# A change to a kernel

A Trainium2 kernel in raw Bass. Each change is traced through the code before it is run; then its result is given, and at the end why.

## The inputs

From the reference program:

~~~python
kernel_name = 'mk_adaln_d1_jaxref_r8_8e0eb6'
~~~

The reference program's inputs, by name, type and shape:

~~~text
L0_attn_x: float32 [8, 512, 128]
L0_attn_Wq: float32 [128, 128]
L0_attn_bq: float32 [128]
L0_attn_Wk: float32 [128, 128]
L0_attn_bk: float32 [128]
L0_attn_Wv: float32 [128, 128]
L0_attn_bv: float32 [128]
L0_attn_Wo: float32 [128, 128]
L0_attn_bo: float32 [128]
L0_attn_Wpk: float32 [128, 128]
L0_attn_bpk: float32 [128]
L0_attn_Wpq: float32 [128, 128]
L0_attn_bpq: float32 [128]
L0_attn_rel_emb: float32 [128, 128]
L0_ffn_gate_w: float32 [8, 128]
L0_ffn_expert_gate: float32 [8, 352, 128]
L0_ffn_expert_up: float32 [8, 352, 128]
L0_ffn_expert_down: float32 [8, 128, 352]
L0_ffn_shared_gate: float32 [352, 128]
L0_ffn_shared_up: float32 [352, 128]
L0_ffn_shared_down: float32 [128, 352]
L0_c: float32 [8, 128]
L0_wmod: float32 [128, 768]
~~~

## The kernel

This version passes the check below. Parts that the changes do not touch are left out, as marked.

~~~python
import numpy as np
import concourse.bass as bass
from concourse import mybir
from contextlib import ExitStack
F32 = mybir.dt.float32
BF16 = mybir.dt.bfloat16
ALU = mybir.AluOpType
ACT = mybir.ActivationFunctionType
AX = mybir.AxisListType
B, T, C = 8, 512, 128
H, D = 16, 8
P = 128
NB = T // P
R = P // D
NA = P // R
SPAN = 64
E, F = 8, 352
NE = E + 1
FC = [(0, 128), (128, 128), (256, 96)]
NF = len(FC)
# ... lines 21 to 37 stand in the diff
            return ctx.enter_context(nc.sbuf_tensor(name, shape, dt))
        def sem(name):
# ... lines 40 to 49 stand in the diff
        wu_sb = sb("wu_sb", [P, NE, F])
        wd_sb = sb("wd_sb", [P, NE, NF, C])
        c_sb = sb("c_sb", [P, B])
        mod_in = sb("mod_in", [P, B])
        id_sb = sb("id_sb", [P, P])
        place_sb = sb("place_sb", [P, R])
        own_sb = sb("own_sb", [P, H])
# ... lines 57 to 64 stand in the diff
        mod_next = sb("mod_next", [P, 6])
        ends = sb("ends", [P, 2, 2 * H])
        x_in = sb("x_in", [P, T])
        xc1, rstd1, hT = sb("xc1", [P, T]), sb("rstd1", [P, T]), sb("hT", [P, T])
        xc2, rstd2, h2 = sb("xc2", [P, T]), sb("rstd2", [P, T]), sb("h2", [P, T])
        qk = sb("qk", [P, 2, T])
# ... lines 71 to 79 stand in the diff
        mx = sb("mx", [P, NB, NB])
        neg_max = sb("neg_max", [P, 2, NB])
# ... lines 82 to 89 left out
        probs_flat = probs[:, :, :, :, :].rearrange("p s i n k -> p (s i n k)")
        pT_flat = pT_sb[:, :, :, :].rearrange("p i n q -> p (i n q)")
        hid = probs_flat[:, 0:2 * NF * T].rearrange("p (u t) -> p u t", t=T)
# ... lines 93 to 99 stand in the diff
        S = ps[:, 0:4, :]
        PT0, XB, VB = 4, 6, 7
        loads, tabs, parts_out = sem("loads"), sem("tabs"), sem("parts_out")
        ones_rows, rows_set = sem("ones_rows"), sem("rows_set")
        consts = sem("consts")
        setup_pe, setup_dve, setup_act = sem("setup_pe"), sem("setup_dve"), sem("setup_act")
        rows_out = sem("rows_out")
        chain, chain_prep, chain_setup = sem("chain"), sem("chain_prep"), sem("chain_setup")
        x_loaded, res_loaded, stacked, stored = sem("x_loaded"), sem("res_loaded"), sem("stacked"), sem("stored")
        mean1, cent1, sq1s, var1, rstd1s, h1s = (sem(n) for n in ("mean1", "cent1", "sq1s", "var1", "rstd1s", "h1s"))
        mean2, cent2, sq2s, var2, rstd2s, h2s = (sem(n) for n in ("mean2", "cent2", "sq2s", "var2", "rstd2s", "h2s"))
# ... lines 111 to 124 stand in the diff
            body(B - 1, True)
        block = ctx.enter_context(nc.Block())
        @block.sync
        def _(sp):
            for dst, src in ((rel_sb[:, 0, :], rel), (rel_sb[:, 1, :], rel_rev), (cols_sb[:, :], cols),
                             (w_in[:, 3, :], wpk), (w_in[:, 4, :], wpq), (c_sb[:, :], c),
# ... lines 131 to 151 stand in the diff
                    if not isinstance(value, int):
                        sp.compute_val(value)
                n1, n_stacked, n_heads, n_qk, n_ends = waits
                sp.wait_ge(qk_parts, n1)
                sp.wait_ge(stacked, n_stacked)
                for i in range(3):
                    sp.dma_start(parts_dram[i], part[i][:, :, :]).then_inc(parts_out, 16)
# ... lines 159 to 185 stand in the diff
            sp.wait_ge(stored, 16 * B)
        @block.tensor
# ... lines 188 to 194 stand in the diff
            last.then_inc(setup_pe, 1)
# ... lines 196 to 208 stand in the diff
                mm(ps[:, VB, :], ones_c[:, :], rstd1[:, :]).then_inc(var1, 1)
            def prep_qk(n):
                pe.wait_ge(h1s, n + 1)
                mm(ps[:, XB, :], w_in[:, 0, :], hT[:, :]).then_inc(q_ps, 1)
                mm(ps[:, VB, :], w_in[:, 1, :], hT[:, :]).then_inc(k_ps, 1)
            def prep_v_ends(n):
                pe.wait_ge(qk_done, n + 1)
                for t in range(NB):
                    last = mm(ps[:, XB, t * P:(t + 1) * P], hT[:, t * P:(t + 1) * P], w_in[:, 2, :])
                last.then_inc(v_ps, 1)
                mm(ps[0:2 * H, VB, :], ends[:, 0, :], qk[:, 0, :]).then_inc(eq_ps, 1)
# ... lines 220 to 283 stand in the diff
                    pe.wait_ge(t_dve, b * (2 * H) + 2 * h + i - 1)
                elif h > 0:
# ... lines 286 to 289 left out
            def times_v(b, h, i):
# ... lines 291 to 296 left out
                for n in range(NB):
                    o = ((h % HG) * NB + i) * (D + 1)
                    last = mm(ps[:, VB, o:o + D + 1], pT_sb[:, i, n, :], v_sb[:, (i + n) % NB, h, :], n == 0, n == NB - 1)
                if i == NB - 1 and h % HG == HG - 1:
# ... lines 301 to 318 stand in the diff
                        transpose_probs(b, h - 1, 3)
# ... lines 320 to 328 left out
                mm(ps[:, PT0, :], ones_c[:, :], x1[:, :]).then_inc(mean2, 1)
                pe.wait_ge(sq2s, b + 1)
                mm(ps[:, PT0 + 1, :], ones_c[:, :], rstd2[:, :]).then_inc(var2, 1)
                pe.wait_ge(h2s, b + 1)
# ... lines 333 to 339 stand in the diff
                        if u >= 2:
                            pe.wait_ge(hid_done, b * (NE * NF) + u - 1)
                        mm(ps[0:fn, u % 2, :], wg_sb[:, e, f0:f0 + fn], h2[:, :])
                        mm(ps[0:fn, 2 + u % 2, :], wu_sb[:, e, f0:f0 + fn], h2[:, :]).then_inc(gu_ps, 1)
                def down(e):
# ... lines 345 to 353 left out
                    last.then_inc(dn_ps, 1)
                up(0)
                for e in range(NE):
                    if e + 1 < NE:
                        up(e + 1)
# ... lines 359 to 364 stand in the diff
                last.then_inc(at_ps, 1)
                pe.wait_ge(y_done, b + 1)
# ... lines 367 to 373 stand in the diff
                act.wait_ge(cent, n + 1)
                act.activation(rstd[:, :], xc[:, :], ACT.Square).then_inc(sq, 1)
                act.wait_ge(var, n + 1)
# ... lines 377 to 383 stand in the diff
            def body(b, last_batch):
                for h in range(H + 1):
                    if h < H:
                        act.wait_ge(max_done, b * H + h + 1)
                        for i in range(NB):
                            act.activation(probs[:, h % 2, i, :, :], S[:, :, i * P:(i + 1) * P], ACT.Exp,
                                           bias=neg_max[:, h % 2, i:i + 1]).then_inc(exp_done, 1)
                    if h > 0:
                        copy_probs(b, h - 1, 2)
                        copy_probs(b, h - 1, 3)
                norm(b, cent2, sq2s, var2, rstd2s, xc2, rstd2, PT0 + 1)
                act.wait_ge(gate_in, b + 1)
                act.activation(gp[:, :, :], gl[:, :, :], ACT.Exp).then_inc(gate_exp, 1)
                def silu(e):
                    for f, (f0, fn) in enumerate(FC):
# ... lines 399 to 404 left out
                for e in range(NE):
                    if e + 1 < NE:
# ... lines 407 to 432 stand in the diff
                ins.then_inc(chain_setup, 1)
                dve.wait_ge(chain_setup, done[0])
# ... lines 435 to 439 left out
            for i in (2, 5):
# ... lines 441 to 443 left out
                link(dve.scalar_tensor_tensor(mod_t[:, :, 1], g, -1.0, g, ALU.mult, ALU.max))
                link(dve.tensor_scalar(mod_t[:, :, 1], mod_t[:, :, 1], 0.25, None, ALU.max))
# ... lines 446 to 464 stand in the diff
                ins.then_inc(chain_prep, 1)
                dve.wait_ge(chain_prep, n * CHAIN_PREP + pchain[0])
            def prep_centre(n):
                pchain[0] = 0
                dve.wait_ge(mean1, n + 1)
                dve.tensor_tensor(xc1[:, :], x_in[:, :], ps[:, XB, :], ALU.subtract).then_inc(cent1, 1)
            def prep_norm(n):
                dve.wait_ge(rstd1s, n * 2 + 2)
                step(dve.tensor_tensor(xc1[:, :], xc1[:, :], rstd1[:, :], ALU.mult), n)
                dve.tensor_scalar(hT[:, :], xc1[:, :], mod_next[:, 1:2], mod_next[:, 0:1], ALU.mult, ALU.add).then_inc(h1s, 1)
            def split(parts, src, n, waits, done_sem):
                dve.wait_ge(parts_out, waits)
                for i in range(3):
                    ins = dve.tensor_copy(parts[i], src)
                    if i == 2:
                        ins.then_inc(done_sem, 1)
                        return
                    step(ins, n)
                    step(dve.tensor_tensor(src, src, parts[i], ALU.subtract), n)
            def prep_qk(n):
                dve.wait_ge(q_ps, n + 1)
                dve.tensor_scalar(qk[:, 0, :], ps[:, XB, :], cols_sb[:, 0:1], SCALE, ALU.add, ALU.mult)
                dve.wait_ge(k_ps, n + 1)
                dve.tensor_scalar(qk[:, 1, :], ps[:, VB, :], cols_sb[:, 1:2], None, ALU.add).then_inc(qk_done, 1)
            def prep_v_ends(n):
# ... lines 490 to 495 left out
                dve.tensor_copy(ends_qk[:, 0, :], ps[0:2 * H, VB, :]).then_inc(eq_done, 1)
            def prep_ends_k(n):
                dve.wait_ge(ek_ps, n + 1)
                dve.tensor_copy(ends_qk[:, 1, :], ps[0:2 * H, XB, :]).then_inc(ek_done, 1)
            def prep_split_qk(n):
                dve.wait_ge(ek_ps, n + 1)
                dve.wait_ge(qk_done, n + 1)
                split([p[:, :, :] for p in part], qk[:, :, :], n, n * 96, qk_parts)
            def prep_split_ends(n):
                dve.wait_ge(eq_done, n + 1)
# ... lines 506 to 528 stand in the diff
            def body(b, last_batch):
                count = [0]
                def link(ins):
                    count[0] += 1
                    ins.then_inc(chain, 1)
# ... lines 534 to 542 stand in the diff
                def copy_probs(h, i):
                    dve.wait_ge(t_ps, b * (H * NB) + h * NB + i + 1)
                    dve.tensor_copy(pT_sb[:, i, :, :].rearrange("p n q -> p (n q)"), ps[:, PT0 + i % 2, :]).then_inc(t_dve, 1)
                def context(g):
# ... lines 547 to 549 left out
                    for j in range(HG):
                        hs = slice((g * HG + j) * D, (g * HG + j + 1) * D)
                        last = dve.tensor_tensor(ctx_sb[:, :, hs], v[:, j * NB:(j + 1) * NB, 0:D],
                                                 rsum[:, j * NB:(j + 1) * NB].unsqueeze(2).to_broadcast([P, NB, D]), ALU.mult)
                    last.then_inc(ctx_done, 1)
                for h in range(H + 1):
# ... lines 556 to 569 stand in the diff
                dve.wait_ge(wo_ps, b + 1)
                link(dve.tensor_scalar(x1[:, :], ps[:, PT0 + 1, :], cols_sb[:, 4:5], mod_cur[:, 2:3], ALU.add, ALU.mult))
                dve.wait_ge(res_loaded, b * 16 + 16)
                dve.tensor_tensor(x1[:, :], x1[:, :], x_res[:, :], ALU.add).then_inc(x1_done, 1)
# ... lines 574 to 628 left out
                if not last_batch:
                    def first(n):
                        link(dve.tensor_copy(mod_next[:, :], mods[:, bass.ds(b + 1, 1), :].rearrange("p a i -> p (a i)")))
# ... lines 632 to 641 stand in the diff
                        hidden(e + 1)
# ... lines 643 to 650 left out
def shape_constants():
    r = np.arange(P)
    return {
# ... lines 654 to 659 stand in the diff
    import numpy as _np
    import concourse.bacc as _bacc
    from concourse.bass_utils import run_bass_kernel_spmd as _run
    a = {k: _np.asarray(v) for k, v in inputs.items()}
# ... lines 664 to 682 stand in the diff
    ins = [nc.dram_tensor("in_" + k, v.shape, F32, kind="ExternalInput").ap() for k, v in arrays.items()]
    out = nc.dram_tensor("out", [B, C, T], F32, kind="ExternalOutput").ap()
# ... lines 685 to 687 left out
~~~

## The check

Each version is built for the chip and then run in the instruction-level simulator with its race detector on. The run must end, and the outputs must be finite and agree with the reference within bounds. A version can fail by a data race, a semaphore race, a deadlock, NaN or inf, wrong values, a read of memory that it has not written, or a refusal by the build. The simulator fills memory that was never written with NaN and refuses most reads of bytes that still belong to an earlier tile. The race detector takes semaphore waits and drains, with what follows from them, as order. Queue order serves between TensorE's matmuls and transposes, except in the row-tile case below; on another engine it does not order a compute instruction's write after an earlier compute instruction's read, whatever the distance. It also counts as data races, when nothing orders them, two engines on one PSUM bank and 32-partition quadrant, reads included; two matmuls from different row tiles of one tiling mode into one bank and quadrant; and two Pool instructions in which different Q7 cores both read or both write the same 16 partitions, the cores being counted from each operand's start partition. A wait on an engine's compute instruction covers its earlier compute instructions. Most reads of SBUF or PSUM bytes last written under another tensor's name are refused, padding included.

## Change 1, to the kernel above

~~~diff
--- before.py
+++ after.py
@@ -21,17 +21,19 @@
 SCALE = float(1.0 / np.sqrt(np.float32(D * 3)))
 EPS = 1e-5
 EW = 256
-ZW = 48
+WIN = 256
+SLOTS = 4
+QUAD = 4
+CHUNKS = NB * H // QUAD
 HG = 4
-QK0, QK1 = 64, 64 + 6 * D
-LEFT0, RIGHT0 = QK0 - 6, QK1
-ROWS = QK1 + 6
-WL = {"c_mid": 240, "c_left": 64, "c_right": 64, "p_mid": 240, "p_left": 112, "p_right": 112}
-WS = {"c_mid": 16, "c_left": 64, "c_right": 144, "p_mid": 16, "p_left": 144, "p_right": 16}
-CHAIN = 48
+CONST = 64
+ROWS = CONST + 9
+TAB_V = (-48, -112)
+TAB_W = 176
+CHAIN = 96
 CHAIN_PREP = 9
-def adaln_layer(nc, x, wq, wk, wv, wo, wpk, wpq, rel, rel_rev, cols, q_cols, bv, gate_w, w_gate, w_up,
-                w_down, c, wmod, ident, place, own_head, index, out):
+def adaln_layer(nc, x, wq, wk, wv, wo, wpk, wpq, rel, rel_rev, cols, k_cols, bv, gate_w, w_gate, w_up,
+                w_down, c, wmod, ident, place, own_head, own_quad, skew_mask, index, out):
     ctx = ExitStack()
     with ctx:
         def sb(name, shape, dt=F32):
@@ -40,10 +42,11 @@
             return ctx.enter_context(nc.semaphore(name))
         parts_dram = nc.dram_tensor("parts", [3, P, 2, T], BF16, kind="Internal").ap()
         ends_dram = nc.dram_tensor("end_parts", [3, 2 * H, 2, T], BF16, kind="Internal").ap()
-        rows_dram = nc.dram_tensor("position_rows", [P, 6, EW], F32, kind="Internal")
+        skew_dram = nc.dram_tensor("c2p_windows", [H, NB, P, WIN], F32, kind="Internal")
+        rows_dram = nc.dram_tensor("position_rows", [P, 2, EW], F32, kind="Internal")
         w_in = sb("w_in", [P, 6, P])
         cols_sb = sb("cols_sb", [P, 6])
-        qcols = sb("qcols", [P, 2, H])
+        qcols = sb("qcols", [P, H])
         bv_sb = sb("bv_sb", [P, P])
         gw_sb = sb("gw_sb", [P, E])
         wg_sb = sb("wg_sb", [P, NE, F])
@@ -57,8 +60,11 @@
         index_sb = sb("index_sb", [P, E])
         ones_c = sb("ones_c", [P, P])
         eps_sb = sb("eps_sb", [P, 1])
-        wx = sb("wx", [P, 2, H, P])
-        tab = {k: sb("tab_" + k, [P, H, w]) for k, w in WL.items()}
+        own4_sb = sb("own4_sb", [P, QUAD])
+        mask_sb = sb("mask_sb", [P, P])
+        wx = sb("wx", [P, H, P])
+        tab = [sb(f"tab{side}", [P, H, TAB_W]) for side in range(2)]
+        pk_quad = sb("pk_quad", [P, QUAD, P])
         mods = sb("mods", [P, B, 6])
         mod_t = sb("mod_t", [P, B, 2])
         mod_cur = sb("mod_cur", [P, 6])
@@ -71,9 +77,11 @@
         part = [sb(f"part{i}", [P, 2, T], BF16) for i in range(3)]
         e_part = [p[0:2 * H, :, :] for p in part]
         q_rows = sb("q_rows", [ROWS, H, T], BF16)
-        k_rows = sb("k_rows", [ROWS, H, T], BF16)
+        k_rows = [sb(f"k_rows{side}", [ROWS, H, T], BF16) for side in range(2)]
+        win = sb("win", [P, SLOTS, NB, WIN])
+        raw = sb("raw", [P, 2, QUAD, P])
+        c2p = sb("c2p", [P, 2, QUAD, P])
         v_sb = sb("v_sb", [P, NB, H, D + 1])
-        q_exp = sb("q_exp", [P, NB * NA * ZW])
         k_exp = sb("k_exp", [P, T])
         probs = sb("probs", [P, 2, NB, NB, P])
         pT_sb = sb("pT_sb", [P, NB, NB, P])
@@ -93,7 +101,8 @@
         ends_qk = probs_flat[0:2 * H, 2 * NF * T:(2 * NF + 2) * T].rearrange("p (u t) -> p u t", t=T)
         sg = pT_flat[:, 0:2 * T].rearrange("p (u t) -> p u t", t=T)
         acc = pT_flat[:, 2 * T:2 * T + NB * C].rearrange("p (n c) -> p n c", n=NB)
-        ext = probs_flat[:, 0:6 * EW].rearrange("p (i w) -> p i w", i=6)
+        ext = probs_flat[:, 0:2 * EW].rearrange("p (i w) -> p i w", i=2)
+        pos = probs_flat[:, 2 * EW:2 * EW + 2 * P].rearrange("p (i s) -> p i s", i=2)
         wm_sb = probs_flat[:, 6 * EW:6 * EW + 6 * P].rearrange("p (i n) -> p i n", i=6)
         rel_sb = pT_flat[:, 0:2 * P].rearrange("p (i n) -> p i n", i=2)
         ps = ctx.enter_context(nc.psum_tensor("ps", [P, 8, T], F32))
@@ -111,14 +120,20 @@
         q_ps, k_ps, v_ps, eq_ps, ek_ps = (sem(n) for n in ("q_ps", "k_ps", "v_ps", "eq_ps", "ek_ps"))
         qk_done, v_done, eq_done, ek_done = (sem(n) for n in ("qk_done", "v_done", "eq_done", "ek_done"))
         qk_parts, e_parts = sem("qk_parts"), sem("e_parts")
-        xq_ps, xk_ps, xq_done, xk_done = (sem(n) for n in ("xq_ps", "xk_ps", "xq_done", "xk_done"))
+        xk_ps, xk_done = sem("xk_ps"), sem("xk_done")
+        raw_ps, raw_done, mask_chain, c2p_done = (sem(n) for n in ("raw_ps", "raw_done", "mask_chain", "c2p_done"))
+        c2p_out = [sem(f"c2p_out{i}") for i in range(2)]
+        win_in = [sem(f"win_in{i}") for i in range(SLOTS)]
+        win_zero, zeroed = sem("win_zero"), sem("zeroed")
         s_ps, max_done, exp_done = sem("s_ps"), sem("max_done"), sem("exp_done")
         t_ps, t_dve, t_act, pv_ps, ctx_done = (sem(n) for n in ("t_ps", "t_dve", "t_act", "pv_ps", "ctx_done"))
         ct_ps, ct_done, wo_ps, x1_done = (sem(n) for n in ("ct_ps", "ct_done", "wo_ps", "x1_done"))
         lg_ps, gate_in, gate_exp, comb_done = (sem(n) for n in ("lg_ps", "gate_in", "gate_exp", "comb_done"))
         gu_ps, silu_done, hid_done, dn_ps, acc_done = (sem(n) for n in ("gu_ps", "silu_done", "hid_done", "dn_ps", "acc_done"))
         at_ps, y_done = sem("at_ps"), sem("y_done")
-        N_STACK = 24
+        N_STACK = 30
+        def raw_chunks(e):
+            return range((e - 5) * CHUNKS // 4, (e - 4) * CHUNKS // 4)
         def batches(eng, body):
             with eng.Fori(0, B - 1) as b:
                 body(b, False)
@@ -131,21 +146,25 @@
                              (wm_sb[:, :, :].rearrange("p i n -> p (i n)"), wmod), (id_sb[:, :], ident),
                              (own_sb[:, :], own_head), (w_in[:, 0, :], wq), (w_in[:, 1, :], wk),
                              (w_in[:, 2, :], wv), (w_in[:, 5, :], wo), (place_sb[:, :], place),
-                             (qcols[:, :, :], q_cols), (bv_sb[:, :], bv.partition_broadcast(P)),
+                             (qcols[:, :], k_cols), (bv_sb[:, :], bv.partition_broadcast(P)),
+                             (own4_sb[:, :], own_quad), (mask_sb[:, :], skew_mask),
                              (gw_sb[:, :], gate_w), (index_sb[:, :], index.partition_broadcast(P)),
                              (wg_sb[:, :, :], w_gate), (wu_sb[:, :, :], w_up),
                              (wd_sb[:, :, 0, :], w_down[0:P]), (wd_sb[:, :, 1, :], w_down[P:2 * P]),
                              (wd_sb[0:F - 2 * P, :, 2, :], w_down[2 * P:F])):
                 sp.dma_start(dst, src).then_inc(loads, 16)
             sp.dma_start(x_in[:, :], x[0, :, :]).then_inc(x_loaded, 16)
+            sp.wait_ge(win_zero, 1)
+            for h in range(H):
+                sp.dma_start(skew_dram.ap()[h].rearrange("n p w -> p n w"), win[:, h % SLOTS, :, :]).then_inc(zeroed, 16)
             sp.wait_ge(setup_dve, 4)
             sp.dma_start(rows_dram.ap(), ext).then_inc(rows_out, 16)
             sp.wait_ge(rows_out, 16)
-            for i, name in enumerate(("c_mid", "c_left", "c_right", "p_mid", "p_left", "p_right")):
+            for side in range(2):
                 for h in range(H):
-                    src = bass.AP(rows_dram, h * D * 6 * EW + i * EW + WS[name],
-                                  [[6 * EW, D], [-1, R], [1, WL[name]]])
-                    sp.dma_start(tab[name][:, h, :], src).then_inc(tabs, 16)
+                    src = bass.AP(rows_dram, (h * D * 2 + side) * EW + 128 + TAB_V[side],
+                                  [[2 * EW, D], [-1, R], [1, TAB_W]])
+                    sp.dma_start(tab[side][:, h, :], src).then_inc(tabs, 16)
             def stack_rows(n):
                 waits = n + 1, n * (16 * N_STACK), n * (H * NB), n * 96 + 48, n * 96 + 96
                 for value in waits:
@@ -159,27 +178,55 @@
                 sp.wait_ge(parts_out, n_qk)
                 sp.wait_ge(s_ps, n_heads)
                 for j, (iq, ik) in enumerate(((0, 0), (0, 1), (1, 0), (1, 1), (0, 2), (2, 0))):
-                    for rows, src in ((q_rows, parts_dram[iq, :, 0, :]), (k_rows, parts_dram[ik, :, 1, :])):
-                        sp.dma_start(rows[QK0 + D * j:QK0 + D * j + D, :, :],
+                    for rows, src in ((q_rows, parts_dram[iq, :, 0, :]), (k_rows[0], parts_dram[ik, :, 1, :]),
+                                      (k_rows[1], parts_dram[ik, :, 1, :])):
+                        sp.dma_start(rows[D * j:D * j + D, :, :],
                                      src.rearrange("(h d) t -> d h t", d=D)).then_inc(stacked, 16)
                 sp.wait_ge(e_parts, n1)
                 for i in range(3):
                     sp.dma_start(ends_dram[i], e_part[i]).then_inc(parts_out, 16)
                 sp.wait_ge(parts_out, n_ends)
                 for i in range(3):
-                    for side, row in enumerate((LEFT0, RIGHT0)):
+                    for side in range(2):
                         hs = slice(side * H, side * H + H)
-                        for rows, r, col in ((q_rows, row + i, 0), (k_rows, row + 3 + i, 1)):
+                        for rows, r, col in ((q_rows, CONST + 3 * side + i, 0), (k_rows[side], CONST + 6 + i, 1)):
                             sp.dma_start(rows[r:r + 1, :, :],
                                          ends_dram[i, hs, col, :].rearrange("(o h) t -> o h t", o=1)).then_inc(stacked, 16)
+            def load_window(h):
+                sp.dma_start(win[:, h % SLOTS, :, :], skew_dram.ap()[h].rearrange("n p w -> p n w")).then_inc(win_in[h % SLOTS], 16)
+            def store_c2p(n):
+                waits = [n * (16 * CHUNKS // 2) + (16 * CHUNKS // 2) * k // QUAD for k in (1, 4)]
+                counts = [n * CHUNKS + c + 1 for c in range(CHUNKS)]
+                for value in waits + counts:
+                    if not isinstance(value, int):
+                        sp.compute_val(value)
+                for c in range(CHUNKS):
+                    g, i = divmod(c, NB)
+                    sp.wait_ge(c2p_done, counts[c])
+                    dst = bass.AP(skew_dram, (g * QUAD * NB + i) * P * WIN,
+                                  [[WIN + 1, P], [NB * P * WIN, QUAD], [1, P]])
+                    sp.dma_start(dst, c2p[:, c % 2, :, :]).then_inc(c2p_out[c % 2], 16)
+                    if g == 2 and i == 0:
+                        for k in range(2):
+                            sp.wait_ge(c2p_out[k], waits[0])
+                        for h in range(SLOTS):
+                            load_window(h)
+                for k in range(2):
+                    sp.wait_ge(c2p_out[k], waits[1])
             sp.wait_ge(rows_set, 1)
             stack_rows(0)
+            sp.wait_ge(zeroed, 16 * H)
+            store_c2p(0)
             def body(b, last):
                 sp.dma_start(x_res[:, :], x[bass.ds(b, 1), :, :].rearrange("a p n -> p (a n)")).then_inc(res_loaded, 16)
+                for h in range(SLOTS, H):
+                    sp.wait_ge(max_done, b * H + h - SLOTS + 1)
+                    load_window(h)
                 if not last:
                     sp.wait_ge(cent1, b + 1)
                     sp.dma_start(x_in[:, :], x[bass.ds(b + 1, 1), :, :].rearrange("a p n -> p (a n)")).then_inc(x_loaded, 16)
                     stack_rows(b + 1)
+                    store_c2p(b + 1)
                 sp.wait_ge(y_done, b + 1)
                 sp.dma_start(out[bass.ds(b, 1), :, :].rearrange("a p n -> p (a n)"), y_sb[:, :]).then_inc(stored, 16)
             batches(sp, body)
@@ -188,7 +235,7 @@
         def _(pe):
             def mm(o, l, r_, start=True, stop=True):
                 return pe.matmul(o, l, r_, start=start, stop=stop)
-            pe.wait_ge(loads, 16 * 23)
+            pe.wait_ge(loads, 16 * 25)
             pe.wait_ge(setup_act, 1)
             for i in range(6):
                 last = mm(ps[:, 0, i * B:(i + 1) * B], wm_sb[:, i, :], mod_in[:, :], True, True)
@@ -196,13 +243,12 @@
             mm(ps[:, 1, 0:P], w_in[:, 3, :], rel_sb[:, 0, :]).then_inc(setup_pe, 1)
             mm(ps[:, 2, 0:P], w_in[:, 4, :], rel_sb[:, 1, :]).then_inc(setup_pe, 1)
             pe.wait_ge(consts, 2)
-            def expand_q(n, hn):
-                mm(ps[:, XB, :], wx[:, 0, hn, :], hT[:, :]).then_inc(xq_ps, 1)
-            def expand_k(n, hn):
-                mm(ps[:, XB, :], wx[:, 1, hn, :], hT[:, :]).then_inc(xk_ps, 1)
+            def expand_k(hn, bank):
+                mm(ps[:, bank, :], wx[:, hn, :], hT[:, :]).then_inc(xk_ps, 1)
             def prep_mean(n):
                 pe.wait_ge(x_loaded, n * 16 + 16)
-                pe.wait_ge(xk_done, n * H)
+                if not isinstance(n, int):
+                    pe.wait_ge(xk_done, n * H)
                 mm(ps[:, XB, :], ones_c[:, :], x_in[:, :]).then_inc(mean1, 1)
             def prep_var(n):
                 pe.wait_ge(sq1s, n + 1)
@@ -220,64 +266,62 @@
             def prep_ends_k(n):
                 pe.wait_ge(v_done, n + 1)
                 mm(ps[0:2 * H, XB, :], ends[:, 1, :], qk[:, 1, :]).then_inc(ek_ps, 1)
-            def prep_x0q(n):
-                pe.wait_ge(ek_done, n + 1)
-                expand_q(n, 0)
-            def prep_x0k(n):
-                pe.wait_ge(xq_done, n * H + 1)
-                expand_k(n, 0)
-            pe.wait_ge(setup_dve, 4)
-            for stage in (prep_mean, prep_var, prep_qk, prep_v_ends, prep_ends_k, prep_x0q, prep_x0k):
+            def prep_expand(n):
+                pe.wait_ge(eq_done, n + 1)
+                expand_k(0, VB)
+            def prep_raw(n, c):
+                g, i = divmod(c, NB)
+                if c == 0:
+                    pe.wait_ge(ek_done, n + 1)
+                elif c == 1:
+                    pe.wait_ge(xk_done, n * H + 1)
+                else:
+                    pe.wait_ge(raw_done, n * CHUNKS + c - 1)
+                rows = slice(QUAD * D * g, QUAD * D * (g + 1))
+                mm(ps[:, XB + c % 2, :], qk[rows, 0, i * P:(i + 1) * P],
+                   pk_quad[rows, :, :].rearrange("p h s -> p (h s)")).then_inc(raw_ps, 1)
+            pe.wait_ge(setup_dve, 4 + QUAD)
+            for stage in (prep_mean, prep_var, prep_qk, prep_v_ends, prep_ends_k, prep_expand):
                 stage(0)
-            pe.wait_ge(tabs, 16 * 6 * H)
+            for c in range(CHUNKS):
+                prep_raw(0, c)
+            pe.wait_ge(tabs, 16 * 2 * H)
             def scores(b, h):
-                pe.wait_ge(xq_done, b * H + h + 1)
                 pe.wait_ge(xk_done, b * H + h + 1)
                 if h > 0:
                     pe.wait_ge(exp_done, b * (H * NB) + h * NB)
                 kx = k_exp[:, :].rearrange("p (n k) -> p n k", n=NB)
                 for n in (2, 1, 3, 0):
-                    order = [i for i in range(NB) if i != (0 if n == 3 else 3)]
-                    def base(i, start, stop):
+                    Sn = S[:, n, :].rearrange("p (i k) -> p i k", i=NB)
+                    def base(i, start, stop, keys=(0, P), side=None):
                         j = (i + n) % NB
-                        lo, hi = (QK0, QK1) if n == 0 else (0, QK1) if j < i else (QK0, ROWS)
-                        return mm(S[:, n, i * P:(i + 1) * P], q_rows[lo:hi, h, i * P:(i + 1) * P],
-                                  k_rows[lo:hi, h, j * P:(j + 1) * P], start, stop)
+                        side = side if side is not None else int(j > i)
+                        return mm(Sn[:, i, keys[0]:keys[1]], q_rows[:, h, i * P:(i + 1) * P],
+                                  k_rows[side][:, h, j * P + keys[0]:j * P + keys[1]], start, stop)
+                    if n == 0:
+                        for i in range(NB):
+                            base(i, i == 0, False, (0, SPAN), 0)
+                            base(i, False, False, (SPAN, P), 1)
+                        for a in range(NA):
+                            side = int(a >= NA // 2)
+                            v = -R * a - TAB_V[side]
+                            last = mm(Sn[:, :, R * a:R * a + R], tab[side][:, h, v:v + P], kx[:, :, R * a:R * a + R],
+                                      False, a == NA - 1)
+                        last.then_inc(s_ps, 1)
+                        continue
+                    wrap = 0 if n == 3 else NB - 1
+                    order = [i for i in range(NB) if i != wrap]
                     for i in order:
                         base(i, i == order[0], False)
-                    if n == 0:
-                        base(NB - 1, False, False)
-                    if n == 2:
-                        base(NB - 1, False, True).then_inc(s_ps, 1)
-                        continue
-                    Sn = S[:, n, :].rearrange("p (i k) -> p i k", i=NB)
-                    for a in range(NA):
-                        ks = slice(R * a, R * a + R)
-                        if n == 0:
-                            mm(Sn[:, :, ks], tab["p_mid"][:, h, 112 - R * a:240 - R * a], kx[:, :, ks], False, False)
-                        elif n == 1 and a < NA // 2:
-                            mm(Sn[64:128, 0:3, ks], tab["p_right"][:, h, 48 - R * a:112 - R * a], kx[:, 1:4, ks], False, False)
-                        elif n == 3 and a >= NA // 2:
-                            mm(Sn[0:64, 1:4, ks], tab["p_left"][:, h, 112 - R * a:176 - R * a], kx[:, 0:3, ks], False, False)
-                    jobs = []
-                    for i in range(NB):
-                        for a0 in range(2):
-                            for g in range(4):
-                                a = 2 * g + a0
-                                if n == 0:
-                                    jobs.append((i, g, a, 0, P, "c_mid", 112 - R * a))
-                                elif n == 3 and a < NA // 2 and i > 0:
-                                    jobs.append((i, g, a, 64 + R * a, P, "c_left", 0))
-                                elif n == 1 and a > NA // 2 - 1 and i < NB - 1:
-                                    jobs.append((i, g, a, 0, R * a - 48, "c_right", 112 - R * a))
-                    for m, (i, g, a, c0, c1, name, t0) in enumerate(jobs):
-                        A = i * NA + a
-                        w0 = 2 * ZW * (A // 2) + 32 * (A % 2)
-                        last = mm(Sn[32 * g:32 * g + 32, i, c0:c1], q_exp[:, w0:w0 + 32],
-                                  tab[name][:, h, t0:t0 + c1 - c0], False, n == 0 and m >= len(jobs) - 4)
-                    if n > 0:
-                        last = base(0 if n == 3 else NB - 1, False, True)
-                    last.then_inc(s_ps, 1)
+                    if n == 1:
+                        for a in range(NA // 2):
+                            ks, v = slice(R * a, R * a + R), SPAN - R * a - P - TAB_V[1]
+                            mm(Sn[SPAN:P, 0:NB - 1, ks], tab[1][:, h, v:v + SPAN], kx[:, 1:NB, ks], False, False)
+                    if n == 3:
+                        for a in range(NA // 2, NA):
+                            ks, v = slice(R * a, R * a + R), P - R * a - TAB_V[0]
+                            mm(Sn[0:SPAN, 1:NB, ks], tab[0][:, h, v:v + SPAN], kx[:, 0:NB - 1, ks], False, False)
+                    base(wrap, False, True).then_inc(s_ps, 1)
             def transpose_probs(b, h, i):
                 pe.wait_ge(exp_done, b * (H * NB) + h * NB + i + 1)
                 if i >= 2:
@@ -301,18 +345,16 @@
                     last.then_inc(pv_ps, 1)
             def body(b, last_batch):
                 pe.wait_ge(stacked, b * (16 * N_STACK) + 16 * N_STACK)
+                pe.wait_ge(raw_done, b * CHUNKS + CHUNKS)
                 for h in range(H + 1):
                     if h < H:
                         scores(b, h)
                     if h < H - 1:
-                        expand_q(b, h + 1)
+                        expand_k(h + 1, XB)
                     if h > 0:
                         transpose_probs(b, h - 1, 0)
                         transpose_probs(b, h - 1, 1)
                         times_v(b, h - 1, 0)
-                    if h < H - 1:
-                        pe.wait_ge(xq_done, b * H + h + 2)
-                        expand_k(b, h + 1)
                     if h > 0:
                         times_v(b, h - 1, 1)
                         transpose_probs(b, h - 1, 2)
@@ -333,7 +375,7 @@
                 for t in range(NB):
                     last = mm(ps[:, PT0, t * E:(t + 1) * E], h2[:, t * P:(t + 1) * P], gw_sb[:, :])
                 last.then_inc(lg_ps, 1)
-                preps = [] if last_batch else [prep_mean, prep_var, prep_qk, prep_v_ends, prep_ends_k, prep_x0q, prep_x0k]
+                preps = [] if last_batch else [prep_mean, prep_var, prep_qk, prep_v_ends, prep_ends_k]
                 def up(e):
                     for f, (f0, fn) in enumerate(FC):
                         u = e * NF + f
@@ -359,6 +401,11 @@
                     down(e)
                     if e < len(preps):
                         preps[e](b + 1)
+                        if preps[e] is prep_ends_k:
+                            prep_expand(b + 1)
+                    elif not last_batch:
+                        for c in raw_chunks(e):
+                            prep_raw(b + 1, c)
                 pe.wait_ge(acc_done, (b + 1) * NE)
                 for t in range(NB):
                     last = pe.transpose(ps[:, PT0 + 1, t * P:(t + 1) * P], acc[:, t, :], id_sb[:, :])
@@ -367,7 +414,7 @@
             batches(pe, body)
         @block.scalar
         def _(act):
-            act.wait_ge(loads, 16 * 23)
+            act.wait_ge(loads, 16 * 25)
             act.activation(mod_in[:, :], c_sb[:, :], ACT.Silu).then_inc(setup_act, 1)
             act.wait_ge(consts, 1)
             def norm(n, cent, sq, var, done, xc, rstd, src_bank):
@@ -377,7 +424,14 @@
                 act.activation(rstd[:, :], ps[:, src_bank, :], ACT.Ln, bias=eps_sb[:, 0:1]).then_inc(done, 1)
                 act.wait_ge(done, n * 2 + 1)
                 act.activation(rstd[:, :], rstd[:, :], ACT.Exp, scale=-0.5).then_inc(done, 1)
+            def copy_raw(n, c):
+                act.wait_ge(raw_ps, n * CHUNKS + c + 1)
+                if not isinstance(n, int) or c >= 2:
+                    act.wait_ge(c2p_done, n * CHUNKS + c - 1)
+                act.activation(raw[:, c % 2, :, :].rearrange("p h s -> p (h s)"), ps[:, XB + c % 2, :], ACT.Copy).then_inc(raw_done, 1)
             norm(0, cent1, sq1s, var1, rstd1s, xc1, rstd1, VB)
+            for c in range(CHUNKS):
+                copy_raw(0, c)
             def copy_probs(b, h, i):
                 act.wait_ge(t_ps, b * (H * NB) + h * NB + i + 1)
                 act.activation(pT_sb[:, i, :, :].rearrange("p n q -> p (n q)"), ps[:, PT0 + i % 2, :], ACT.Copy).then_inc(t_act, 1)
@@ -407,26 +461,43 @@
                         silu(e + 1)
                     if not last_batch and e == 1:
                         norm(b + 1, cent1, sq1s, var1, rstd1s, xc1, rstd1, VB)
+                    if not last_batch and e >= 5:
+                        for c in raw_chunks(e):
+                            copy_raw(b + 1, c)
             batches(act, body)
         @block.gpsimd
         def _(pool):
-            for rows in (q_rows, k_rows):
-                pool.memset(rows[:, :, :], 1.0).then_inc(ones_rows, 1)
-            pool.wait_ge(ones_rows, 2)
-            for rows in (q_rows, k_rows):
-                last = pool.memset(rows[0:LEFT0, :, :], 0.0)
-            last.then_inc(rows_set, 1)
+            for rows in [q_rows] + k_rows:
+                pool.memset(rows[:, :, :], 0.0).then_inc(ones_rows, 1)
+            pool.wait_ge(ones_rows, 3)
+            pool.memset(q_rows[CONST:ROWS, :, :], 1.0)
+            pool.memset(k_rows[0][CONST:CONST + 3, :, :], 1.0)
+            pool.memset(k_rows[1][CONST:CONST + 6, :, :], 1.0).then_inc(ones_rows, 1)
+            pool.wait_ge(ones_rows, 4)
+            pool.memset(k_rows[1][CONST:CONST + 3, :, :], 0.0).then_inc(rows_set, 1)
+            def make_c2p(n, c):
+                pool.wait_ge(raw_done, n * CHUNKS + c + 1)
+                if not isinstance(n, int) or c >= 2:
+                    pool.wait_ge(c2p_out[c % 2], n * (16 * CHUNKS // 2) + (c // 2) * 16)
+                pool.tensor_tensor(c2p[:, c % 2, :, :], mask_sb[:, :].unsqueeze(1).to_broadcast([P, QUAD, P]),
+                                   raw[:, c % 2, :, 0:1].to_broadcast([P, QUAD, P]), ALU.mult).then_inc(mask_chain, 1)
+                pool.wait_ge(mask_chain, n * CHUNKS + c + 1)
+                pool.tensor_tensor(c2p[:, c % 2, :, :], c2p[:, c % 2, :, :], raw[:, c % 2, :, :], ALU.add).then_inc(c2p_done, 1)
+            pool.wait_ge(loads, 16 * 25)
+            for c in range(CHUNKS):
+                make_c2p(0, c)
+            with pool.Fori(1, B) as n:
+                for c in range(CHUNKS):
+                    make_c2p(n, c)
         @block.vector
         def _(dve):
             dve.memset(ones_c[:, :], 1.0 / C)
             dve.memset(v_sb[:, :, :, :], 1.0)
-            dve.memset(q_exp[:, :], 0.0)
+            dve.memset(win[:, :, :, :], 0.0).then_inc(win_zero, 1)
             dve.memset(eps_sb[:, :], EPS).then_inc(consts, 1)
-            dve.wait_ge(loads, 16 * 23)
-            for i in range(2):
-                last = dve.tensor_copy(wx[:, i, :, :].rearrange("p h (d r) -> p (h d) r", r=R),
-                                       w_in[:, i, :].unsqueeze(2).to_broadcast([P, P, R]))
-            last.then_inc(consts, 1)
+            dve.wait_ge(loads, 16 * 25)
+            dve.tensor_copy(wx[:, :, :].rearrange("p h (d r) -> p (h d) r", r=R),
+                            w_in[:, 1, :].unsqueeze(2).to_broadcast([P, P, R])).then_inc(consts, 1)
             done = [0]
             def link(ins):
                 done[0] += 1
@@ -446,19 +517,23 @@
                 link(dve.tensor_tensor(g, mod_t[:, :, 0], mod_t[:, :, 1], ALU.mult))
             link(dve.tensor_copy(mod_next[:, :], mods[:, 0, :]))
             dve.wait_ge(setup_pe, 3)
-            for k, (lead, col) in enumerate(((64, 2), (65, 3))):
-                row = ext[:, 3 * k, :]
-                link(dve.tensor_scalar(row[:, lead:lead + P], ps[:, 1 + k, 0:P], cols_sb[:, col:col + 1], None, ALU.add))
-                first, final = row[:, lead:lead + 1], row[:, lead + P - 1:lead + P]
-                link(dve.tensor_copy(row[:, 0:lead], first.to_broadcast([P, lead])))
-                link(dve.tensor_copy(row[:, lead + P:EW], final.to_broadcast([P, EW - lead - P])))
-                left, right = (first, final) if k == 0 else (final, first)
-                link(dve.tensor_scalar(ext[:, 3 * k + 1, :], row, left, None, ALU.subtract))
-                link(dve.tensor_scalar(ext[:, 3 * k + 2, :], row, right, None, ALU.subtract))
-                for side, end in enumerate((left, right)):
-                    dve.tensor_scalar(ends[:, k, side * H:(side + 1) * H], own_sb[:, :], end,
-                                      None if k == 0 else SCALE, ALU.mult,
-                                      *(() if k == 0 else (ALU.mult,))).then_inc(setup_dve, 1)
+            for k, col in enumerate((2, 3)):
+                link(dve.tensor_scalar(pos[:, k, :], ps[:, 1 + k, 0:P], cols_sb[:, col:col + 1], None, ALU.add))
+            end = [[pos[:, 0, 0:1], pos[:, 0, P - 1:P]], [pos[:, 1, P - 1:P], pos[:, 1, 0:1]]]
+            for k, scale in enumerate((1.0, SCALE)):
+                for side in range(2):
+                    dve.tensor_scalar(ends[:, k, side * H:(side + 1) * H], own_sb[:, :], end[k][side], scale,
+                                      ALU.mult, ALU.mult)
+            lead = EW // 2 - SPAN + 1
+            for side in range(2):
+                row = ext[:, side, :]
+                link(dve.tensor_scalar(row[:, lead:lead + P], pos[:, 1, :], end[1][side], None, ALU.subtract))
+                dve.tensor_copy(row[:, 0:lead], row[:, lead:lead + 1].to_broadcast([P, lead])).then_inc(setup_dve, 1)
+                dve.tensor_copy(row[:, lead + P:EW], row[:, lead + P - 1:lead + P].to_broadcast([P, EW - lead - P])).then_inc(setup_dve, 1)
+            link(dve.tensor_copy(mod_t[:, 0, 0:1], end[0][1]))
+            link(dve.tensor_scalar(pos[:, 0, :], pos[:, 0, :], mod_t[:, 0, 0:1], None, ALU.subtract))
+            for j in range(QUAD):
+                dve.tensor_scalar(pk_quad[:, j, :], pos[:, 0, :], own4_sb[:, j:j + 1], None, ALU.mult).then_inc(setup_dve, 1)
             pchain = [0]
             def step(ins, n):
                 pchain[0] += 1
@@ -506,23 +581,17 @@
                 dve.wait_ge(ek_done, n + 1)
                 split(e_part, ends_qk, n, n * 96 + 48, e_parts)
             place_b = place_sb[:, :].unsqueeze(1).to_broadcast([P, T // R, R])
-            def expand_q(n, h):
-                dve.wait_ge(xq_ps, n * H + h + 1)
-                dve.scalar_tensor_tensor(q_exp[:, :].rearrange("p (a z) -> p a z", z=ZW)[:, :, 0:R],
-                                         ps[:, XB, :].rearrange("p (a r) -> p a r", r=R), qcols[:, 0, h:h + 1],
-                                         place_b, ALU.add, ALU.mult).then_inc(xq_done, 1)
-            def expand_k(n, h):
+            def expand_k(n, h, bank):
                 dve.wait_ge(xk_ps, n * H + h + 1)
                 dve.scalar_tensor_tensor(k_exp[:, :].rearrange("p (a r) -> p a r", r=R),
-                                         ps[:, XB, :].rearrange("p (a r) -> p a r", r=R), qcols[:, 1, h:h + 1],
+                                         ps[:, bank, :].rearrange("p (a r) -> p a r", r=R), qcols[:, h:h + 1],
                                          place_b, ALU.add, ALU.mult).then_inc(xk_done, 1)
             prep_centre(0)
             prep_norm(0)
             prep_qk(0)
             prep_v_ends(0)
             prep_ends_k(0)
-            expand_q(0, 0)
-            expand_k(0, 0)
+            expand_k(0, 0, VB)
             prep_split_qk(0)
             prep_split_ends(0)
             assert pchain[0] == 9, pchain
@@ -534,9 +603,18 @@
                     dve.wait_ge(chain, b * CHAIN + count[0])
                 link(dve.tensor_copy(mod_cur[:, :], mods[:, bass.ds(b, 1), :].rearrange("p a i -> p (a i)")))
                 def head_max(h):
+                    w = win[:, h % SLOTS, :, :]
+                    dve.wait_ge(win_in[h % SLOTS], b * (16 * H // SLOTS) + 16 * (h // SLOTS) + 16)
                     for m, n in enumerate((2, 1, 3, 0)):
                         dve.wait_ge(s_ps, b * (H * NB) + h * NB + m + 1)
-                        ins = dve.tensor_reduce(mx[:, n, :], S[:, n, :].rearrange("p (i k) -> p i k", i=NB), AX.X, ALU.max)
+                        Sn = S[:, n, :].rearrange("p (i k) -> p i k", i=NB)
+                        if n == 1:
+                            link(dve.tensor_tensor(Sn[:, 0:NB - 1, 0:SPAN], Sn[:, 0:NB - 1, 0:SPAN], w[:, 0:NB - 1, SPAN + P:WIN], ALU.add))
+                        elif n == 3:
+                            link(dve.tensor_tensor(Sn[:, 1:NB, SPAN:P], Sn[:, 1:NB, SPAN:P], w[:, 1:NB, 0:SPAN], ALU.add))
+                        elif n == 0:
+                            link(dve.tensor_tensor(Sn, Sn, w[:, :, SPAN:SPAN + P], ALU.add))
+                        ins = dve.tensor_reduce(mx[:, n, :], Sn, AX.X, ALU.max)
                     link(ins)
                     dve.tensor_reduce(neg_max[:, h % 2, :], mx[:, :, :].rearrange("p n i -> p i n"), AX.X, ALU.max,
                                       negate=True).then_inc(max_done, 1)
@@ -556,14 +634,12 @@
                     if h < H:
                         head_max(h)
                     if h < H - 1:
-                        expand_q(b, h + 1)
+                        expand_k(b, h + 1, XB)
                     if h > HG and (h - 1) % HG == 0:
                         context((h - 1) // HG - 1)
                     if h > 0:
                         copy_probs(h - 1, 0)
                         copy_probs(h - 1, 1)
-                    if h < H - 1:
-                        expand_k(b, h + 1)
                 context(H // HG - 1)
                 dve.wait_ge(ct_ps, b + 1)
                 dve.tensor_copy(ctxT[:, :], ps[:, PT0, :]).then_inc(ct_done, 1)
@@ -632,10 +708,9 @@
                         prep_centre(n)
                     def fifth(n):
                         prep_ends_k(n)
+                        expand_k(n, 0, VB)
                         prep_split_qk(n)
-                    after = {0: first, 1: prep_norm, 2: prep_qk, 3: prep_v_ends, 4: fifth,
-                             5: lambda n: expand_q(n, 0), 6: lambda n: expand_k(n, 0),
-                             7: prep_split_ends}
+                    after = {0: first, 1: prep_norm, 2: prep_qk, 3: prep_v_ends, 4: fifth, 5: prep_split_ends}
                 hidden(0)
                 for e in range(NE):
                     if e + 1 < NE:
@@ -654,6 +729,8 @@
         "ident": np.eye(P, dtype=np.float32),
         "place": ((r % R)[:, None] == np.arange(R)[None, :]).astype(np.float32) * np.float32(SCALE),
         "own_head": ((r // D)[:, None] == np.arange(H)[None, :]).astype(np.float32),
+        "own_quad": ((r // D % QUAD)[:, None] == np.arange(QUAD)[None, :]).astype(np.float32),
+        "skew_mask": -(r[:, None] + r[None, :] < P).astype(np.float32),
         "index": np.arange(E, dtype=np.float32) - E,
     }
 def kernel(**inputs):
@@ -664,19 +741,19 @@
     at = {k[8:]: v for k, v in a.items() if k.startswith("L0_attn_")}
     ff = {k[7:]: v for k, v in a.items() if k.startswith("L0_ffn_")}
     const = shape_constants()
-    bias_dr = lambda v: _np.repeat(v.reshape(H, D).T, R, axis=0)
     up = lambda e, s: _np.concatenate([e, s[None]]).transpose(2, 0, 1)
     arrays = {
         "x": at["x"].transpose(0, 2, 1),
         "wq": at["Wq"].T, "wk": at["Wk"].T, "wv": at["Wv"].T, "wo": at["Wo"].T,
         "wpk": at["Wpk"].T, "wpq": at["Wpq"].T, "rel": at["rel_emb"].T, "rel_rev": at["rel_emb"][::-1].T,
         "cols": _np.stack([at["bq"], at["bk"], at["bpk"], at["bpq"], at["bo"], at["bo"]], axis=1),
-        "q_cols": _np.stack([bias_dr(at["bq"]), bias_dr(at["bk"])], axis=1),
+        "k_cols": _np.repeat(at["bk"].reshape(H, D).T, R, axis=0),
         "bv": at["bv"], "gate_w": ff["gate_w"].T,
         "w_gate": up(ff["expert_gate"], ff["shared_gate"]), "w_up": up(ff["expert_up"], ff["shared_up"]),
         "w_down": _np.concatenate([ff["expert_down"], ff["shared_down"][None]]).transpose(2, 0, 1),
         "c": a["L0_c"].T, "wmod": a["L0_wmod"],
-        "ident": const["ident"], "place": const["place"], "own_head": const["own_head"], "index": const["index"],
+        "ident": const["ident"], "place": const["place"], "own_head": const["own_head"],
+        "own_quad": const["own_quad"], "skew_mask": const["skew_mask"], "index": const["index"],
     }
     arrays = {k: _np.ascontiguousarray(v) for k, v in arrays.items()}
     nc = _bacc.Bacc("TRN2", target_bir_lowering=False, num_devices=1)
~~~

### Trace

**Step 1. Diff by hunk.**
- Constants: WIN 256, SLOTS 4, QUAD 4, CHUNKS = 4·16/4 = 16, ROWS 73, TAB_W 176, CHAIN 48→96. CHAIN_PREP stays 9.
- DRAM: `skew_dram` is new and `rows_dram` shrinks.
- SBUF: `qcols`, `wx` and `tab` shrink, `q_exp` goes, `k_rows` becomes two tensors. `win`, `raw`, `c2p`, `pk_quad`, `own4_sb` and `mask_sb` are new.
- Views: `ext` shrinks, `pos` is new in `probs_flat`.
- Semaphores: raw_ps, raw_done, mask_chain, c2p_done, c2p_out[2], win_in[4], win_zero and zeroed are new. N_STACK is 30.
- Sync: two more loads, zero stores to the skew buffer, table loads, three stacked destinations, `load_window`, `store_c2p`.
- PE: `expand_k(hn, bank)`, `prep_expand`, `prep_raw` (banks 6 and 7), rewritten `scores`.
- ACT: `copy_raw`. Pool: new row memsets and `make_c2p`.
- DVE: new setup, single K expansion, window adds in `head_max`, moved preps.
- Host: new constants and arrays.

**Step 2. Does SBUF still fit?** Per-partition bytes removed: qcols 128, wx 16384, tab 832·64 = 53248, k_rows 16384, q_exp 6144, total 92288. Added: 64 + 8192 + 22528 + 32768 + 16384 (win) + 4096 (raw) + 4096 (c2p) + 2048 + 512 + 16 = 90704. The total falls.

**Step 3. Do the chain counts agree?** `head_max` linked once per head. Now it links once plus three window adds, so 16·3 = 48 more, and 48 + 48 = 96 = CHAIN. Preparation: one step in `prep_norm`, four in each split, 9 in all. Loads rise by two, matching 25. Stacked: 6·3 + 3·2·2 = 30.

**Step 4. Setup on DVE.** `pos` is linked before `end` is read. Each side links its middle row before the two edge copies. `setup_dve` gets 4 from these, enough for the row store, then 4 from `pk_quad`. PE waits for `4 + QUAD` = 8. The in-place write of `pos[:, 0, :]` follows `link(dve.tensor_copy(mod_t[:, 0, 0:1], end[0][1]))`, whose wait covers the earlier `ends` reads. `lead` = 65, the middle ends at 193 and 63 columns remain, so all of `ext` is written.

**Step 5. Row constants.** Pool zeroes all rows. It sets q_rows 64–72 to 1, k_rows[0] 64–66 to 1 and k_rows[1] 64–69 to 1, waits for count 4, then clears k_rows[1] 64–66. DMAs fill k row 70 onward and q rows 64–69. Rows 48–63 stay zero. The waits `ones_rows, 3` and `ones_rows, 4` order the overlapping memsets.

**Step 6. Can raw matmuls from different row tiles collide?** Chunk 3 uses rows 0–31 in bank 7; chunk 4 uses rows 32–63 in bank 6. Chunk 4 waits `raw_done` ≥ 3, so chunk 2 has left bank 6. Chunk 5 waits ≥ 4, so chunk 3 has left bank 7. Chunk 15 waits ≥ 14, past chunk 13. Chunk 0 waits `ek_done` for XB, and chunk 1 waits `xk_done` for VB. The banks are guarded.

**Step 7. Who else touches the operands of `prep_raw`?** The stationary operand is `qk[rows, 0, i * P:(i + 1) * P]`. Its writers on DVE are `prep_qk` and, further on, `split([p[:, :, :] for p in part], qk[:, :, :], n, n * 96, qk_parts)`. Inside `split` stands `step(dve.tensor_tensor(src, src, parts[i], ALU.subtract), n)`: it subtracts the BF16 part from `qk` itself, twice, leaving only the residual.

Is that subtraction held behind the raw reads? `prep_split_qk` waits `ek_ps` ≥ n+1 and `qk_done` ≥ n+1. `ek_ps` comes from the end matmul in `prep_ends_k`, which PE issues before `prep_expand` and every `prep_raw`. It covers the old readers of `qk` (`eq_ps`, `ek_ps`) but none of the 16 raw reads. `split` adds only `dve.wait_ge(parts_out, waits)`, which is 0 for n = 0.

Prologue, n = 0: DVE runs `expand_k(0, 0, VB)`, raising `xk_done` to 1, then `prep_split_qk(0)`: copy part0, wait its step, subtract into `qk`. PE issues raw chunk 0 after `ek_done` ≥ 1 and chunk 1 after `xk_done` ≥ 1. Chunk 2 then waits `raw_done` ≥ 1, an ACT increment. None of these waits names a DVE split step, and no DVE wait names `raw_ps` or `raw_done`. A PE read of `qk[0:32, 0, 128:256]` and a DVE write over all of `qk[:, :, :]` are therefore unordered. Chunks 2 to 15 are exposed too.

**Step 8. Could an indirect chain close it?** The chain would have to run from raw through ACT, Pool and SP back to DVE before the subtraction. DVE between `ek_done` and the first subtraction waits only on `xk_ps`, `ek_ps`, `qk_done`, `parts_out` ≥ 0 and its own step. `xk_ps` comes from PE before `prep_raw`. No chain exists. In the loop, `fifth` runs the split at e = 4, while PE issues raw chunks from e = 5 with only `ek_done`, `xk_done` and `raw_done` as their own waits. PE's `up` at e = 5 does wait on `hid_done`, which may order those reads after the split. They would then read the residual instead of q, a value fault.

**Step 9. Remaining: DMA side.** Pool rewrites c2p slot c%2 only after `c2p_out` ≥ n·128 + (c//2)·16, so one DMA per slot is in flight and its semaphore counts are exact. At c = 8, `waits[0]` = n·128 + 32 covers chunks 0–3, which are heads 0–3. Skewed rows end at 127·257 + 127 = 32766, inside 128·256 = 32768. `zeroed` ≥ 256 precedes the first skewed store and window load.

**Step 10. Is there a circular wait in the prologue?** PE raw waits on ACT's copy. ACT waits on Pool's `c2p_done`, and Pool waits on `c2p_out` from SP. SP reaches `store_c2p(0)` after `stack_rows(0)`, which needs `qk_parts` and `e_parts` from DVE. DVE's splits need no raw result. No cycle appears, so the run reaches the unordered accesses.

**Step 11. `scores`, briefly.** Each bank starts with one `start=True` matmul that covers all four quadrants. By the Trainium skill's PSUM page, this clears the whole bank's bits there, so later pieces overwrite first and then add. DVE adds the window only after that bank's `s_ps`.

**Step 12. Weighing.** The space, counts, banks and DMA slots close. The fault is the new PE read of `qk` by `prep_raw` beside the in-place subtraction in `split`, with no wait in either direction in the prologue. It is certain in the order graph and is met before any output can be compared. Wrong values from residual q would only follow. The forecast is a data race on `qk`.

Verdict before the run: it fails with a data race (chance of passing: 4 in 100).

### Result

The version failed with a data race.

~~~text
RaceCondition: Single-core race (core 0)
WRITE(qk) without proper synchronization with prior op READ(qk) which is PE instruction #20, but this WRITE is only synchronized with PE instructions through #19.
Prior Instruction I-480 :  PE Matmult wait:S[ek_done]>=1 out=[dt.float32@ps_set+3072:[[4096, 128], [1, 512]]] in=[dt.float32@pk_quad_set:[[512, 32], [1, 512]], dt.float32@qk_set:[[1024, 32], [1, 128]]] start_tensor_calc=True stop_tensor_calc=True tile_size=(32, 128) tile_position=(0, 0)  update:S[raw_ps]++1
Current Instruction I-5127 : DVE TensorTensor wait:S[chain_prep]>=2 out=[dt.float32@qk_set:[[1024, 128], [1, 1024]]] in=[dt.float32@qk_set:[[1024, 128], [1, 1024]], dt.bfloat16@part0_set:[[1024, 128], [1, 1024]]] op=AluOpType.subtract  update:S[chain_prep]++1
~~~

## Trying a fix

Step 7 found this fault: the WRITE is the `split` subtraction, at `chain_prep` >= 2. It knows PE through #19, while PE #20 is raw chunk 0, reading 32 rows of `qk`. A repair must give all 16 chunks an unsplit q; waiting instead would deadlock, because `store_c2p` follows `stack_rows`.

~~~diff
--- before.py
+++ after.py
@@ -279,5 +279,5 @@
                     pe.wait_ge(raw_done, n * CHUNKS + c - 1)
                 rows = slice(QUAD * D * g, QUAD * D * (g + 1))
-                mm(ps[:, XB + c % 2, :], qk[rows, 0, i * P:(i + 1) * P],
+                mm(ps[:, XB + c % 2, :], xc1[rows, i * P:(i + 1) * P],
                    pk_quad[rows, :, :].rearrange("p h s -> p (h s)")).then_inc(raw_ps, 1)
             pe.wait_ge(setup_dve, 4 + QUAD)
@@ -560,4 +560,5 @@
                 dve.wait_ge(q_ps, n + 1)
                 dve.tensor_scalar(qk[:, 0, :], ps[:, XB, :], cols_sb[:, 0:1], SCALE, ALU.add, ALU.mult)
+                dve.tensor_scalar(xc1[:, :], ps[:, XB, :], cols_sb[:, 0:1], SCALE, ALU.add, ALU.mult)
                 dve.wait_ge(k_ps, n + 1)
                 dve.tensor_scalar(qk[:, 1, :], ps[:, VB, :], cols_sb[:, 1:2], None, ALU.add).then_inc(qk_done, 1)
~~~

`xc1` is free once `h1s` is raised, and `q_ps` follows that. `ek_done` covers the copy for chunk 0. The next write, in `prep_centre`, waits for `mean1`, which PE issues after the raw reads. No space, chain count or semaphore changes, and the loop also reads q instead of its residual. The risks are a use of `xc1` in left-out lines and a later fault that the race hid; passing is likelier than not. Chance of passing: 77 in 100.

The patched version failed with a data race.

~~~text
RaceCondition: Serialization hazard (Pool instruction with Q7 core 0 writing SBUF partitions 64-79 then Pool instruction with Q7 core 4 writing SBUF partitions 64-79): the earlier instruction is Pool instruction #11 and engine Pool is only synchronized with Pool instructions through #10 when the current instruction issues; two Q7 cores both reading, or both writing, the same 16 SBUF partitions at the same time can corrupt data and hang the Pool engine (seen on trn2 hardware). Make the Pool engine wait for the earlier instruction's completion before it issues the current one.
Earlier instruction:
I-4825 :  PL Memset wait:S[ones_rows]>=4 out=[dt.bfloat16@k_rows1_set+524288:[[8192, 3], [1, 8192]]] mode=Const constant=0  update:S[rows_set]++1
Current instruction:
[cut]
~~~

### A second try, on top of the first

The race on `qk` no longer shows; another fault that it hid does. Pool #11 is the memset of `k_rows[1][CONST:CONST + 3, :, :]`, which waits `ones_rows` >= 4 and raises `rows_set`. Its operand starts at partition 64, so Q7 core 0 writes 64-79. The text of the current instruction is cut, but the next printed Pool instruction is the first `tensor_tensor` of `make_c2p`. Its output starts at partition 0, so core 4 writes 64-79. Pool waits there on `loads` and `raw_done`, and neither follows that memset; it knows Pool only through #10. The change added both instructions. A repair needs a Pool wait on `rows_set`, placed beside the `loads` wait. The other shift of start partition, to 64 from full-row memsets, already waits on `ones_rows`, and every `make_c2p` operand starts at 0.

~~~diff
--- before.py
+++ after.py
@@ -484,4 +484,5 @@
                 pool.wait_ge(mask_chain, n * CHUNKS + c + 1)
                 pool.tensor_tensor(c2p[:, c % 2, :, :], c2p[:, c % 2, :, :], raw[:, c % 2, :, :], ALU.add).then_inc(c2p_done, 1)
+            pool.wait_ge(rows_set, 1)
             pool.wait_ge(loads, 16 * 25)
             for c in range(CHUNKS):
~~~

The wait covers the last memset and, with it, the earlier Pool instructions, so core 4 starts after core 0 is done. `rows_set` reaches 1 once and is never lowered; SP waits for the same value, and nothing that raises it depends on `make_c2p`, so no cycle appears. What remains is a later fault in the loop, the skewed DMA or the values that these two races hid. The counts recounted so far close, which favours passing. Chance of passing: 77 in 100.

The patched version passed the check.

The run bears out both patches together; each cures its fault, though no run held the Pool wait alone, and nothing ran on a chip. `xc1` gives the raw reads a q that no split changes, and the `rows_set` wait adds one order that was needed. The price is a second write of q in `prep_qk` and a longer hold on `xc1`.

## Why change 1 failed

The deciding rule comes from the check: a write and another engine's read of the same bytes must be ordered by waits or drains, directly or by what follows from them. Before change 1 the printed PE readers of `qk` were the two end products, and `ek_ps` covered both.

The second fault falls under the check's Pool rule: two Q7 cores may not both write the same 16 partitions unless a wait or a drain orders the two instructions, and the cores are counted from each operand's start partition. Before the change the memset that raised `rows_set` was Pool's last instruction.

Both faults can do harm on a chip; the second message says that its hazard can corrupt data and hang the Pool engine. The Trainium skill's architecture page calls unsynchronised concurrent access to the same memory a real hazard, and its GPSIMD page says that consecutive Pool instructions are not a barrier between the cores. In the loop of the failing version the raw reads likely come after the split and would use the residual (not run); in the prologue chunks 6 to 15 would use it too.

The trace in hindsight. The forecast was right. Step 7 decided it by following `src` into `qk[:, :, :]` and finding no DVE wait on `raw_ps` or `raw_done`; step 8 ruled out an indirect chain. The trace's example was chunk 1, while the message names chunk 0; both are exposed.

Step 7 goes too far with "Chunks 2 to 15 are exposed too", and so does step 12 with "no wait in either direction in the prologue". Chunk 6 waits for `copy_raw` of chunk 4, that for `make_c2p` of chunk 2, and that for the store of chunk 0, which SP issues only after its wait on `qk_parts` in `stack_rows(0)`. `qk_parts` rises after both subtractions. Chunks 0 to 5 are therefore unordered, while chunks 6 to 15 are ordered after the split and would read the residual. Step 10 names the links of this chain, but the trace did not apply them to the reads.

The trace missed the second fault. Step 5 checked the memsets against each other and stopped at the last one, without asking which Pool instruction follows it and from which partition that one starts. Step 9 took up the waits of `make_c2p` for its DMA slots only.

The remark in step 8 that raw chunks would read the residual was hedged, and the first failing run stopped before the loop. In the patched version the chunks read `xc1`, so its pass does not test that remark. The pass agrees with what steps 6, 9 and 10 closed.

To carry over. When a change adds a later reader of a buffer that another engine overwrites in place, check that the overwrite is ordered after the new reader, directly or through a chain of waits, and not merely after the old ones, or that the reader has a copy of its own. An order in which the reader comes after the overwrite quiets the race but gives it the wrong value. When it adds Pool work, compare the start partitions of its operands with those of the earlier Pool instructions. Where different cores would both read or both write the same 16 partitions, check that a wait covers the earlier instruction.
